# A change to a kernel

A Trainium2 kernel in raw Bass. Each change is traced through the code before it is run; then its result is given, and at the end why.

## The inputs

The reference program's inputs, by name, type and shape:

~~~text
x: float32 [8, 100, 512]
ctx_1024: float32 [8, 722, 512]
L0_attn_Wi: float32 [512, 512]
L0_attn_bi: float32 [512]
L0_attn_Wg: float32 [512, 512]
L0_attn_bg: float32 [512]
L0_attn_Wo: float32 [512, 512]
L0_attn_bo: float32 [512]
L0_xattn_gamma_media: float32 [512]
L0_xattn_beta_media: float32 [512]
L0_xattn_gamma_lat: float32 [512]
L0_xattn_beta_lat: float32 [512]
L0_xattn_Wq: float32 [512, 1024]
L0_xattn_bq: float32 [1024]
L0_xattn_Wkv: float32 [512, 2048]
L0_xattn_bkv: float32 [2048]
L0_xattn_Wo: float32 [1024, 512]
L0_xattn_bo: float32 [512]
L0_ffn_Wr: float32 [512, 8]
L0_ffn_br: float32 [8]
L0_ffn_W1: float32 [8, 512, 2048]
L0_ffn_W2: float32 [8, 2048, 512]
~~~

## The kernel

This version passes the check below. Parts that the changes do not touch are left out, as marked.

~~~python
from contextlib import ExitStack
import numpy as np
import concourse.bass as bass
from concourse import mybir
from concourse.alu_op_type import AluOpType as ALU
F32 = mybir.dt.float32
F32R = mybir.dt.float32r
I32 = mybir.dt.int32
ACT = mybir.ActivationFunctionType
AX = mybir.AxisListType.X
B, T, D = 8, 100, 512
MEDIA = 722
HEADS, DH = 8, 128
INNER = HEADS * DH
FFN, E = 2048, 8
P = 128
ND = D // P
NTOK = B * T
EPS = 1e-5
HALF = 4
HT = HALF * T
MC = -(-MEDIA // P)
KC = MC + 1
# ... lines 24 to 29 stand in the diff
RLAST = ROWS - (RT - 1) * P
GROUPS = [[0, 1], [2, 3], [4, 5, 6]]
GW = 2 * P + RLAST
TILE = 128
# ... lines 34 to 40 stand in the diff
def rows_of(tile):
    return RLAST if tile == RT - 1 else P
def segments(group):
    lo = group[0] * P
    hi = min(ROWS, (group[-1] + 1) * P)
    out = []
    while lo < hi:
        end = min(hi, (lo // T + 1) * T)
# ... lines 49 to 51 left out
class Chain:
    def __init__(self, eng, sem):
        self.eng, self.sem, self.n, self.turn, self.per = eng, sem, 0, None, 0
    def add(self, ins):
        ins.then_inc(self.sem, 1)
        self.n += 1
        return ins
    def join(self):
        v = self.n if self.turn is None else self.turn * self.per + self.n
        self.eng.wait_ge(self.sem, v)
# ... lines 62 to 66 left out
    def again(self):
        assert self.n - self.start == self.per, (self.n - self.start, self.per)
        self.n, self.turn = self.start, None
class Ring:
    def __init__(self, banks, read, begin):
        self.banks, self.read, self.begin, self.n, self.turn, self.per = banks, read, begin, 0, 0, 0
    def at(self, turn, per, first):
        assert per % 2 == 0
# ... lines 75 to 86 left out
class Memory:
    def __init__(self, nc):
        self.nc = nc
        self.at = -(-nc.sbuf_base // 64) * 64
        self.end = nc.sbuf_usable_end
        self.placed = []
    def __call__(self, name, shape, dtype=F32):
        size = int(np.prod(shape[1:])) * 4
        t = self.nc.alloc_sbuf_tensor_at(name, shape, dtype, offset=self.at)
        self.placed.append((t, self.at))
        self.at += -(-size // 64) * 64
        assert self.at <= self.end, (name, self.at, self.end)
        return t
    def over(self, other, name, shape, dtype=F32):
        at = [at for t, at in self.placed if t is other][0]
        return self.nc.alloc_sbuf_tensor_at(name, shape, dtype, offset=at)
def build(nc, a, out):
    mem = Memory(nc)
    ctx = ExitStack()
    def sem(name):
        return ctx.enter_context(nc.semaphore(name))
    bank = [ctx.enter_context(nc.psum_tensor(f"bank{k}", [P, 512], F32)) for k in range(8)]
    def dram(name, shape, dtype=F32):
        return nc.dram_tensor(name, shape, dtype, kind="Internal").ap()
    d_ln = dram("scr_latents", (B, T, D))
    d_x1 = dram("scr_x1", (B, T, D))
    d_q = dram("scr_q", (B, P, ROWS))
    d_c = dram("scr_c", (B, ROWS))
# ... lines 115 to 122 left out
    raw_at = mem.at
    raw = mem("raw", [P, KC, D])
    mvr = mem("mvr", [P, MC, 2])
    rsr = mem("rsr", [P, MC])
    brb = mem("brb", [P, E])
    rec = mem("rec", [P, B + 1, NREC])
    str_ = mem("str_", [P, MC, 6])
# ... lines 130 to 136 left out
    before = mem("before", [P, P])
    ones = mem("ones", [P, P])
    base = mem.at
    wk = mem("wk", [P, HEADS, D])
    wv = mem("wv", [P, ND, INNER])
    wo = mem("wo", [P, HEADS, D])
    base_b = mem.at
    xn_h = mem("xn_h", [P, KC, D], F32R)
# ... lines 145 to 152 stand in the diff
    zt = mem("zt", [P, ND, GW])
    qb = mem("qb", [P, ROWS])
    ot = mem("ot", [P, ROWS])
    x1b = mem("x1b", [P, D])
    x2b = mem("x2b", [P, D])
    x3b = mem("x3b", [P, D])
    x3t = mem("x3t", [P, ND, T])
    cqn = mem("cqn", [P, RT])
    cq = mem("cq", [P, RT])
    stx = mem("stx", [P, 6])
    rbuf = mem("rbuf", [P, NREC])
# ... lines 164 to 169 stand in the diff
    w3_h = [mem(f"w3_h{k}", [P, ND, D], F32R) for k in range(3)]
    w3_l = [mem.over(w3[k], f"w3_l{k}", [P, ND, D], F32R) for k in range(3)]
    crow = mem.over(w3_h[1], "crow", [P, HEADS, HALF, T])
    mem.at = base_b
    xin = mem("xin", [P, B, D])
    xh = mem("xh", [P, B, D])
    hs = mem("hs", [P, ND, NTOK])
# ... lines 177 to 183 left out
    mem.at -= HEADS * HALF * T * 4
# ... lines 185 to 198 left out
    mem.at = base
# ... lines 200 to 209 left out
    after = mem.at
    mem.at = raw_at
# ... lines 212 to 216 left out
    mem.at = after
# ... lines 218 to 242 left out
    s_x = [sem(f"s_xin{b}") for b in range(B)]
    s_w3 = [sem(f"s_w3_{k}") for k in range(3)]
    s_id, s_wk = sem("s_id"), sem("s_wk")
    s_wil = sem("s_wil")
    s_ca, s_wq, s_wb, s_cc, s_zout = sem("s_ca"), sem("s_wq"), sem("s_wb"), sem("s_cc"), sem("s_zout")
    s_dve, s_act, s_pool = sem("s_dve"), sem("s_act"), sem("s_pool")
    s_mva, s_rsa, s_xha, s_tpa, s_tea = sem("s_mva"), sem("s_rsa"), sem("s_xha"), sem("s_tpa"), sem("s_tea")
    s_wa, s_wah, s_wal, s_tha, s_hsh, s_hsl = (sem(n) for n in ("s_wa", "s_wah", "s_wal", "s_tha", "s_hsh", "s_hsl"))
    s_lnout, s_bqs, s_padq, s_padp = sem("s_lnout"), sem("s_bqs"), sem("s_padq"), sem("s_padp")
    s_ugp, s_ugs, s_hsc, s_xr = sem("s_ugp"), sem("s_ugs"), sem("s_hsc"), sem("s_xr")
    s_op, s_x1, s_lnr, s_x1r = sem("s_op"), sem("s_x1"), sem("s_lnr"), sem("s_x1r")
    s_tpl, s_tel, s_qp, s_qe, s_out_a = sem("s_tpl"), sem("s_tel"), sem("s_qp"), sem("s_qe"), sem("s_out_a")
    s_qout = [sem("s_qout0"), sem("s_qout1")]
    s_apart = sem("s_apart")
    s_rawz, s_lat = sem("s_rawz"), sem("s_lat")
    s_cp, s_ce, s_cout = sem("s_cp"), sem("s_ce"), sem("s_cout")
    s_raw, s_rawfree, s_mvr, s_rsr, s_apr, s_ln = (sem(n) for n in (
        "s_raw", "s_rawfree", "s_mvr", "s_rsr", "s_apr", "s_ln"))
    s_qb, s_qbfree, s_x1l, s_x1free, s_x2, s_x2out, s_cq, s_cqfree = (sem(n) for n in (
        "s_qb", "s_qbfree", "s_x1l", "s_x1free", "s_x2", "s_x2out", "s_cq", "s_cqfree"))
    s_tb, s_zb = sem("s_tb"), sem("s_zb")
# ... lines 264 to 269 stand in the diff
    s_w = [sem(f"s_w{k}") for k in range(4)]
    s_wh, s_wl, s_wl2, s_vused = sem("s_wh"), sem("s_wl"), sem("s_wl2"), sem("s_vused")
    s_gat, s_gfree, s_x3g, s_xtp, s_xth, s_xtl = (sem(n) for n in (
        "s_gat", "s_gfree", "s_x3g", "s_xtp", "s_xth", "s_xtl"))
    s_hp, s_gelu, s_htp, s_hth, s_htl, s_yp, s_yo, s_out, s_yofree = (sem(n) for n in (
        "s_hp", "s_gelu", "s_htp", "s_hth", "s_htl", "s_yp", "s_yo", "s_out", "s_yofree"))
    def bc(vec, n, parts=P):
# ... lines 277 to 291 left out
    TB0, HI0 = KC + 2, KC + 2 * ND + 2
    TB_USES = KC + 2 * RT + 1
    ZB_USES = 3 * (ND + 1) + 1
    HI_USES = KC + 2 * ND + 2 * RT
    qbank = [bank[2], bank[3], bank[0], bank[1]]
    s_pair = [(bank[0], bank[1]), (bank[2], bank[3])]
# ... lines 298 to 305 left out
            if chain:
                chain.leave(B - 1)
        body(B - 1, [e for e in plan if e[0][-1] != "+"])
    def steps(run, b, events):
        for what, k in events:
            if what[-1] == "+":
                run(b + 1, [(what[:-1], k)])
# ... lines 313 to 319 stand in the diff
    norms += [("A", 2), ("A", 3), ("B", 2), ("B", 3), ("C", 2), ("C", 3)]
    norms += [("H", b) for b in range(HALF, B)]
    obank = [bank[6], bank[7], bank[0], bank[1], bank[2], bank[3], bank[6], bank[7]]
    stds = [e for e in norms if e[0] in "AB"]
    slot_plan = [("M", 0), ("W", 0), ("M", 1), ("H", 0), ("W", 1), ("M", 2), ("H", 1), ("W", 2), ("O", 0), ("W", 3),
                 ("G", 1), ("M", 3), ("H", 2), ("W", 4), ("O", 1), ("X", 1), ("H", 3), ("W", 5), ("O", 2), ("W", 6),
                 ("O", 3), ("R", 0), ("K", 1), ("W", 7)]
# ... lines 327 to 330 left out
    def slots(eng, body, chain=None, per=0):
# ... lines 332 to 338 left out
        def expert(e):
            at = (lambda r: ctl[0:1, r, e:e + 1]) if isinstance(e, int) else (lambda r: ctl[0:1, r, bass.ds(e, 1)])
            n0 = eng.value_load(at(0), min_val=0, max_val=NSLOT - 2)
            n1 = eng.value_load(at(1), min_val=0, max_val=NSLOT - 2)
# ... lines 343 to 356 left out
    def split_products(pe, dest, pairs, start, stop):
        n = len(pairs)
        for k, ((lh, ll), (rh, rl)) in enumerate(pairs):
            pe.matmul(dest, lh, rh, start=start and k == 0, stop=False)
            pe.matmul(dest, lh, rl, start=False, stop=False)
            last = pe.matmul(dest, ll, rh, start=False, stop=stop and k == n - 1)
        return last
    with ctx:
        block = ctx.enter_context(nc.Block())
        @block.sync
        def _(sp):
            def load_queries(b):
                sp.dma_start(qb[:], d_q[b]).then_inc(s_qb, 16)
            def load_bias_rows(b):
                m = (RT - 1) * P
                sp.dma_start(cqn[:, 0:RT - 1], d_c[b, 0:m].rearrange("(i p) -> p i", p=P),
                             allow_slow_non_contiguous=True).then_inc(s_cq, 16)
                sp.dma_start(cqn[0:RLAST, RT - 1:RT], d_c[b, m:ROWS].rearrange("(p o) -> p o", o=1)).then_inc(s_cq, 16)
# ... lines 375 to 377 left out
                       (ab[:], a["ab"]), (bq[:], a["bq"]), (gl[:], bc(a["gl"], D)), (bl[:], bc(a["bl"], D)),
                       (box[:], bc(a["bo_x"], D)), (gm[:], bc(a["gm"], D)), (bm[:], bc(a["bm"], D)), (bk[:], a["bk"])]
            assert len(loads_a) - 2 == N_CA
            for dst, src in loads_a[:2]:
                sp.dma_start(dst, src).then_inc(s_id, 16)
            for k, name in enumerate(("WiT", "WgT", "WoT")):
                sp.dma_start(w3[k][:], a[name].rearrange("(c p) n -> p c n", p=P)).then_inc(s_w3[k], 16)
# ... lines 385 to 390 stand in the diff
                sp.dma_start(raw[0:MLAST, MC - 1, :], a["ctx"][b, (MC - 1) * P:MEDIA, :]).then_inc(s_raw, 16)
            sp.wait_ge(s_rawz, 1)
            load_context(0, 0)
            sp.dma_start(wq[:], a["Wq"].rearrange("(c p) n -> p c n", p=P)).then_inc(s_wq, 16)
            loads_c = [(desc[:], a["desc"]), (eid[:], a["eid"]), (tokv[0:T, :], a["tokv"]),
                       (before[:], a["before"]), (ones[:], a["ones"]), (ones8[:], a["ones"][:, 0:E]),
                       (inner[:], a["inner"]), (sizes[:], a["sizes"]),
                       (iota[:], a["iota"]), (brb[:], bc(a["br"], E)), (bv[:], a["bv"]),
                       (wr[:], a["Wr"].rearrange("(c p) e -> p c e", p=P))]
            for dst, src in loads_c:
                sp.dma_start(dst, src).then_inc(s_cc, 16)
            assert len(loads_c) == N_CC
            sp.wait_ge(s_op, B)
            sp.dma_start(wk[:], a["WkT"].rearrange("(h p) d -> p h d", p=P)).then_inc(s_wk, 16)
            for b in range(B):
# ... lines 406 to 412 stand in the diff
                    load_queries(0)
                for bb in range(HALF):
                    sp.dma_start(d_q[half * HALF + bb].rearrange("p (h t) -> p h t", h=HEADS), qa[:, :, bb, :]
                                 ).then_inc(s_qout[half], 16)
                sp.wait_ge(s_ce, HEADS * (half + 1))
                for bb in range(HALF):
                    b = half * HALF + bb
                    sp.dma_start(d_c[b:b + 1, :].rearrange("o (h t) -> o h t", h=HEADS), crow[0:1, :, bb, :]
                                 ).then_inc(s_cout, 16)
                if not half:
                    for b in range(B):
                        sp.wait_ge(s_x1r, b + 1)
                        sp.dma_start(d_x1[b], xin[0:T, b, :]).then_inc(s_out_a, 16)
# ... lines 426 to 430 left out
            sp.wait_ge(s_out_a, 16 * B)
            sp.dma_start(d_tok[NTOK:NTOK + 1, :], x2b[0:1, :]).then_inc(s_zout, 16)
            sp.dma_start(x1b[0:T, :], d_x1[0]).then_inc(s_x1l, 16)
            sp.wait_ge(s_zout, 16)
            sp.sem_inc(s_x2out, 16)
            def batch(b, events):
                more = ("T+", 0) in events
# ... lines 438 to 444 stand in the diff
                    load_bias_rows(b + 1)
                else:
                    sp.wait_ge(s_qbfree, B)
                    load_weights(0, 0, range(2))
                    sp.wait_ge(s_vused, 1)
                    load_weights(0, 0, range(2, 4))
                sp.wait_ge(s_x2, b + 1)
# ... lines 452 to 468 left out
        def _(pool):
            ch = Chain(pool, s_pool)
            pool.memset(raw[:], 0.0).then_inc(s_rawz, 1)
            def inv_std(dst, var, n, parts, made, at, done):
                pool.wait_ge(made, at)
# ... lines 474 to 481 left out
            def rows_std(turn):
                inv_std(rsr[:], mvr[:, :, 1], MC, P, s_mvr, turn + 1, s_rsr)
            def norm_rows(turn):
                for c in range(MC):
                    r = MLAST if c == MC - 1 else P
                    pool.wait_ge(s_apr, turn * MC + c + 1)
                    ch.add(pool.tensor_tensor(raw[0:r, c, :], raw[0:r, c, :], gm[0:r, :], ALU.mult))
                    ch.join()
                    ch.add(pool.tensor_tensor(raw[0:r, c, :], raw[0:r, c, :], bm[0:r, :], ALU.add))
# ... lines 491 to 494 left out
            def low_weight(k):
                pool.wait_ge(s_wah, k + 1)
                pool.tensor_tensor(weights_a(k, w3_l, wq_l), weights_a(k, w3, wq), weights_a(k, w3_h, wq_h).bitcast(F32),
                                   ALU.subtract).then_inc(s_wil, 1)
# ... lines 499 to 508 left out
            for n, (what, g) in enumerate(stds):
                k, bs = 1 + "AB".index(what), slice(2 * g, 2 * g + 2)
# ... lines 511 to 517 left out
                ch.add(pool.tensor_scalar(rsx[0:T, 1:2], rsx[0:T, 0:1], EPS, 0.0, ALU.add, ALU.add))
                ch.join()
                ch.add(pool.tensor_tensor(rbuf[0:T, 1:2], rsx[0:T, 1:2], phalf[0:T, 0:1], ALU.pow))
                ch.join()
                pool.sem_inc(s_rsx, 1)
            def run(b, events):
                for what, k in events:
                    if what == "R" and k == 0:
# ... lines 526 to 533 stand in the diff
                    elif what == "L" and k == 0:
                        rows_std(b)
                        norm_rows(b)
            run(0, first)
            batches(pool, lambda b, events: steps(run, b, events), ch, POOL_B)
            router_std(B)
            for q in range(2, 4):
                pool.wait_ge(s_wh, q + 1)
                pool.tensor_tensor(wsl[q][:], stage[q][:], wsh[q][:].bitcast(F32), ALU.subtract).then_inc(s_wl2, 1)
# ... lines 543 to 569 left out
        def _(pe):
# ... lines 571 to 578 left out
            for e in range(ND):
                for w in range(2):
                    pe.wait_ge((s_wil, s_wal)[w], 1)
                    for half in range(2):
# ... lines 583 to 586 left out
                        cols = slice(half * HT, (half + 1) * HT)
                        split_products(
                            pe, bank[n % 4][:, 0:HT],
                            [((w3_h[w][:, c, e * P:(e + 1) * P], w3_l[w][:, c, e * P:(e + 1) * P]),
                              (xa_h[:, c, cols], xa_l[:, c, cols])) for c in range(ND)], True, True).then_inc(s_ugp, 1)
                        n += 1
            pe.wait_ge(s_wil, 2)
            for b, chunks in ([(0, [0, 1, 2]), (1, [0, 1, 2]), (0, [3]), (1, [3])]
# ... lines 595 to 600 left out
                cols = slice(b * T, (b + 1) * T)
                last = split_products(pe, obank[b][0:T, :],
                                      [((hs_h[:, c, cols], hs_l[:, c, cols]), (w3_h[2][:, c, :], w3_l[2][:, c, :]))
# ... lines 604 to 607 left out
            def latents(half):
                for bb in range(HALF):
                    b = half * HALF + bb
# ... lines 611 to 618 left out
            for half in range(2):
                pe.wait_ge(s_tel, HALF * (half + 1))
                for h in range(HEADS):
                    n = half * HEADS + h
# ... lines 623 to 626 left out
                    cols = slice(half * HT, (half + 1) * HT)
                    split_products(
                        pe, bank[n % 4][:, 0:HT],
                        [((wq_h[:, c, h * P:(h + 1) * P], wq_l[:, c, h * P:(h + 1) * P]),
                          (xa_h[:, c, cols], xa_l[:, c, cols])) for c in range(ND)], True, True).then_inc(s_qp, 1)
                if not half:
                    latents(1)
                for h in range(HEADS):
                    n = half * HEADS + h
# ... lines 636 to 644 left out
            tb, zb = rings()
            for s in s_zread:
                pe.sem_inc(s, 1)
            def apart():
                pe.sem_inc(s_apart, 1)
            def run(b, events):
                for what, k in events:
# ... lines 652 to 658 stand in the diff
                        if r < P:
                            apart()
                        for c in range(ND):
                            last = pe.transpose(t[:, c * P:c * P + r], raw[0:r, k, c * P:(c + 1) * P], ident[0:r, 0:r])
                        last.then_inc(s_tb, 1)
                    elif what == "Q":
                        dc, hg = k // 2, k % 2
                        if k == 0:
                            pe.wait_ge(s_qb, b * 16 + 16)
                        if k >= 4:
                            pe.wait_ge(s_qread, b * 2 * ND + k - 3)
                        elif not isinstance(b, int) or b > 0:
                            pe.wait_ge(s_exp, b * RT - (k < 2))
                        for hh in range(4):
                            h = hg * 4 + hh
                            last = pe.matmul(qbank[k % 4][:, hh * T:(hh + 1) * T], wk[:, h, dc * P:(dc + 1) * P],
                                             qb[:, h * T:(h + 1) * T], start=True, stop=True)
                        last.then_inc(s_qp2, 1)
                    elif what == "S":
                        if k == 0:
                            tb.all_read(pe)
                            pe.wait_ge(s_qread, (b + 1) * 2 * ND)
                        elif k >= 2:
# ... lines 682 to 692 stand in the diff
                        pe.wait_ge(s_p, b * RT + k + 1)
                        r = rows_of(k)
                        for chunks in (range(0, 4), range(4, KC)):
                            tb.free(pe)
                            t, _, _ = tb.take()
                            if r < P:
                                apart()
                            for n, c in enumerate(chunks):
                                last = pe.transpose(t[:, n * P:n * P + r], pr[k % 3][0:r, c * P:(c + 1) * P],
                                                    ident[0:r, 0:r])
                            last.then_inc(s_tb, 1)
                    elif what == "Z":
                        g, dc = k
                        if k == (0, 0):
                            pe.wait_ge(s_xnl, b * KC + KC)
                        if dc == 0:
                            tb.all_read(pe)
# ... lines 710 to 720 stand in the diff
                        z, _, _ = zb.take()
                        for h, c0, c1 in segments(GROUPS[k]):
                            for dc in range(ND):
                                last = pe.matmul(z[:, c0 - lo:c1 - lo], wv[:, dc, h * P:(h + 1) * P],
                                                 zt[:, dc, c0 - lo:c1 - lo], start=dc == 0, stop=dc == ND - 1)
                        last.then_inc(s_zb, 1)
                    elif what == "Y":
# ... lines 728 to 732 left out
                        last.then_inc(s_zb, 1)
# ... lines 734 to 748 left out
            def batch(b, events):
                tb.at(b, TB_USES, TB0)
                zb.at(b, ZB_USES, 0)
# ... lines 752 to 772 left out
            def slot(n, e, last):
                for what, k in slot_plan:
                    if what == "X":
                        tokens(n + 1)
                    elif what == "M":
# ... lines 778 to 783 left out
                        split_products(
# ... lines 785 to 793 left out
                    elif what == "O":
# ... lines 795 to 799 left out
                        last = split_products(
# ... lines 801 to 807 left out
        def _(act):
            def high_weight(k):
                act.wait_ge((s_w3 + [s_wq, s_wq])[k], 16)
                act.copy(weights_a(k, w3_h, wq_h), weights_a(k, w3, wq)).then_inc(s_wah, 1)
            high_weight(0)
            high_weight(1)
            for b in range(B):
                act.wait_ge(s_tpa, b + 1)
                act.copy(xa_h[:, :, b * T:(b + 1) * T], bank[b][:, 0:ND * T].rearrange("p (c t) -> p c t", c=ND)
# ... lines 817 to 820 left out
            for e in range(ND):
                if e >= 2:
                    act.wait_ge(s_hsc, e - 1)
                for w, dst in enumerate((ug, gg)):
                    for half in range(2):
                        act.wait_ge(s_ugp, n + 1)
                        act.activation(dst[e % 2][:, half * HT:(half + 1) * HT], bank[n % 4][:, 0:HT],
                                       (ACT.Identity, ACT.Sigmoid)[w], bias=ab[:, w, e:e + 1]).then_inc(s_ugs, 1)
# ... lines 829 to 832 left out
                act.copy(hs_h[:, e, :], hs[:, e, :]).then_inc(s_hsh, 1)
# ... lines 834 to 837 left out
            def latents(half):
                for b in range(half * HALF, (half + 1) * HALF):
                    act.wait_ge(s_tpl, b + 1)
                    act.copy(xa_h[:, :, b * T:(b + 1) * T], tbank[b % 2][:, 0:ND * T].rearrange("p (c t) -> p c t", c=ND)
                             ).then_inc(s_tha, 1)
            latents(0)
            for half in range(2):
                for h in range(HEADS):
                    n = half * HEADS + h
                    act.wait_ge(s_qp, n + 1)
                    if half and not h:
                        act.wait_ge(s_qout[0], 16 * HALF)
                        act.wait_ge(s_cout, 16 * HALF)
                    act.activation(qa[:, h, :, :].rearrange("p b t -> p (b t)"), bank[n % 4][:, 0:HT], ACT.Identity,
                                   bias=bqs[:, h:h + 1], scale=float(DH) ** -0.5).then_inc(s_qe, 1)
                if not half:
                    latents(1)
                for h in range(HEADS):
                    n = half * HEADS + h
                    act.wait_ge(s_cp, n + 1)
                    act.copy(crow[0:1, h, :, :].rearrange("p b t -> p (b t)"), zbank[n % 2][0:1, 0:HT]
                             ).then_inc(s_ce, 1)
            act.wait_ge(s_out_a, 16 * B)
            act.wait_ge(s_lnout, 16 * B)
            tb, zb = rings()
            def run(b, events):
                for what, k in events:
                    if what == "T":
                        t, _, n = tb.take()
                        act.wait_ge(s_tb, n)
                        c0, w = tcols(k)
# ... lines 869 to 875 stand in the diff
                        act.copy(qt_h[:, dc, hg * 4 * T:(hg + 1) * 4 * T], qbank[k % 4][:, 0:4 * T]).then_inc(s_hi, 1)
# ... lines 877 to 891 stand in the diff
                        col = (k - g[0]) * P
                        for chunks in (range(0, 4), range(4, KC)):
                            t, _, u = tb.take()
                            act.wait_ge(s_tb, u)
                            n = len(chunks)
                            act.copy(pt_h[:, chunks[0]:chunks[0] + n, col:col + r],
                                     t[:, 0:n * P].rearrange("p (c q) -> p c q", c=n)[:, :, 0:r]).then_inc(s_hi, 1)
                    elif what == "Z":
                        g, dc = k
                        w = sum(rows_of(i) for i in GROUPS[g])
                        z, read, n = zb.take()
                        act.wait_ge(s_zb, n)
                        act.copy(zt[:, dc, 0:w], z[:, 0:w]).then_inc(read, 1)
                    elif what in ("V", "Y"):
                        zb.take()
                    elif what == "R" and k == 2:
                        t, _, n = tb.take()
                        act.wait_ge(s_tb, n)
                        act.copy(x3t[:], t[:, 0:ND * T].rearrange("p (c t) -> p c t", c=ND)).then_inc(s_x3t, 1)
            def batch(b, events):
                tb.at(b, TB_USES, TB0)
                zb.at(b, ZB_USES, 0)
# ... lines 914 to 916 left out
            def high_weights(e, q):
                act.wait_ge(s_w[q % 4], e * 32 + 16 * (q // 4) + 16)
                act.copy(wsh[q][:], stage[q % 4][:]).then_inc(s_wh, 1)
            def tokens(n):
                act.wait_ge(s_xtp, n + 1)
                act.copy(xg_h[:], bank[4][:].rearrange("p (c t) -> p c t", c=ND)).then_inc(s_xth, 1)
            def slot(n, e, last):
                for what, k in slot_plan:
# ... lines 925 to 934 left out
                    elif what == "H":
                        act.wait_ge(s_htp, n * NF + k + 1)
                        act.copy(ht_h[k % 2][:], bank[2 + k % 2][:].rearrange("p (c t) -> p c t", c=4)
# ... lines 938 to 948 left out
        def _(dve):
# ... lines 950 to 957 left out
            def rows_stats(turn):
                dve.wait_ge(s_raw, turn * 32 + 32)
                for c in range(MC):
                    r = MLAST if c == MC - 1 else P
                    ch.add(dve.bn_stats(str_[0:r, c, :], raw[0:r, c, :]))
                ch.join()
                dve.sem_inc(s_apart, 1)
                for c in range(MC):
                    r = MLAST if c == MC - 1 else P
                    ch.add(dve.bn_aggr(mvr[0:r, c, :], str_[0:r, c, :]))
                tally(s_mvr)
            def rows_norm(turn):
                dve.wait_ge(s_rsr, turn + 1)
                for c in range(MC):
                    r = MLAST if c == MC - 1 else P
                    dve.tensor_scalar(raw[0:r, c, :], raw[0:r, c, :], mvr[0:r, c, 0:1], rsr[0:r, c:c + 1],
                                      ALU.subtract, ALU.mult).then_inc(s_apr, 1)
            def low(dst, src, high):
                return dve.tensor_tensor(dst, src, high.bitcast(F32), ALU.subtract)
            def low_weight(k):
                dve.wait_ge(s_wah, k + 1)
                low(w3_l[k][:], w3[k][:], w3_h[k][:]).then_inc(s_wal, 1)
            def low_rows(b, n, src, done):
                dve.wait_ge(s_tha, n + 1)
                part = (slice(None), slice(None), slice(b * T, (b + 1) * T))
                low(xa_l[part], src[:, 0:ND * T].rearrange("p (c t) -> p c t", c=ND), xa_h[part]
# ... lines 984 to 994 left out
            for b in range(B):
                dve.tensor_scalar(xh[0:T, b, :], xin[0:T, b, :], mva[0:T, 0, b, 0:1], rsa[0:T, 0, b:b + 1],
                                  ALU.subtract, ALU.mult).then_inc(s_xha, 1)
# ... lines 998 to 1001 left out
            ch.add(dve.tensor_scalar(bqs[:], bq[:], float(DH) ** -0.5, None, ALU.mult))
            tally(s_bqs)
            for e in range(ND):
                g, u = gg[e % 2], ug[e % 2]
                dve.wait_ge(s_ugs, 4 * e + 4)
                ch.add(dve.tensor_scalar(og[:], g[:], -1.0, 1.0, ALU.mult, ALU.add))
                ch.join()
                ch.add(dve.tensor_tensor(u[:], u[:], og[:], ALU.mult))
                ch.add(dve.memset(g[:].rearrange("p (b t) -> p b t", b=B)[:, :, 0:1], 0.0))
                ch.join()
                dve.tensor_tensor_scan(hs[:, e, :], g[:], u[:], 0.0, ALU.mult, ALU.add).then_inc(s_hsc, 1)
                dve.wait_ge(s_hsh, e + 1)
                low(hs_l[:, e, :], hs[:, e, :], hs_h[:, e, :]).then_inc(s_hsl, 1)
                if e < 2:
                    (rows_stats, rows_norm)[e](0)
            for what, g in norms:
# ... lines 1018 to 1030 left out
                elif what == "B":
                    dve.wait_ge(s_rsa, stds.index(("A", g)) + 2)
                    for b in bs:
                        ch.add(dve.tensor_scalar(xh[0:T, b, :], xin[0:T, b, :], mva[0:T, 1, b, 0:1],
                                                 rsa[0:T, 1, b:b + 1], ALU.subtract, ALU.mult))
# ... lines 1036 to 1042 left out
                elif what == "C":
                    dve.wait_ge(s_rsa, stds.index(("B", g)) + 2)
                    for b in bs:
                        ch.add(dve.scalar_tensor_tensor(xh[0:T, b, :], xh[0:T, b, :], mva[0:T, 2, b, 0:1], gl[0:T, :],
                                                        ALU.subtract, ALU.mult))
                    ch.join()
                    for b in bs:
                        dve.scalar_tensor_tensor(xh[0:T, b, :], xh[0:T, b, :], rsa[0:T, 2, b:b + 1], bl[0:T, :],
                                                 ALU.mult, ALU.add).then_inc(s_lnr, 1)
                elif what == "H":
                    low_rows(g, B + g, tbank[g % 2], s_tel)
# ... lines 1054 to 1061 stand in the diff
            def high_part():
                hi[0] += 1
                dve.wait_ge(s_hi, hi[1] * HI_USES + hi[0])
            def low_weights(e, q):
                dve.wait_ge(s_wh, e * NW + q + 1)
                low(wsl[q][:], stage[q % 4][:], wsh[q][:]).then_inc(s_wl, 1)
            def run(b, events):
                for what, k in events:
                    if what == "T":
                        t, read, _ = tb.take()
                        high_part()
                        c0, w = tcols(k)
                        low(xt_l[:, :, c0:c0 + w], t[:].rearrange("p (c n) -> p c n", c=ND)[:, :, 0:w],
                            xt_h[:, :, c0:c0 + w]).then_inc(read, 1)
                    elif what == "Q":
# ... lines 1077 to 1107 stand in the diff
                        g = [g for g in GROUPS if k in g][0]
                        col = (k - g[0]) * P
                        for chunks in (range(0, 4), range(4, KC)):
                            t, read, _ = tb.take()
                            high_part()
                            n = len(chunks)
                            part = (slice(None), slice(chunks[0], chunks[0] + n), slice(col, col + r))
                            low(pt_l[part], t[:, 0:n * P].rearrange("p (c q) -> p c q", c=n)[:, :, 0:r],
                                pt_h[part]).then_inc(read, 1)
                    elif what == "Z":
                        zb.take()
                    elif what == "V":
                        lo = GROUPS[k][0] * P
                        z, read, n = zb.take()
                        dve.wait_ge(s_zb, n)
# ... lines 1123 to 1128 left out
                    elif what == "Y":
# ... lines 1130 to 1133 left out
                        dve.wait_ge(s_zb, n)
# ... lines 1135 to 1151 left out
                    elif what == "R" and k == 1:
                        dve.wait_ge(s_rsx, b + 1)
                        ch.add(dve.tensor_scalar(x3b[0:T, :], x2b[0:T, :], rbuf[0:T, 0:1], rbuf[0:T, 1:2],
                                                 ALU.subtract, ALU.mult))
# ... lines 1156 to 1166 left out
            def batch(b, events):
                tb.at(b, TB_USES, TB0)
                zb.at(b, ZB_USES, 0)
                hi[0], hi[1] = HI0, b
                steps(run, b, events)
            split_at = first.index(("S", 0))
            run(0, first[:split_at])
            dve.wait_ge(s_qout[1], 16 * HALF)
            for k in range(3):
                ch.add(dve.memset(pr[k][:], 0.0))
            tally(s_padp)
            run(0, first[split_at:])
            batches(dve, batch, ch, DVE_B)
            run(B, [("R", k) for k in range(4)])
            ch.join()
            dve.wait_ge(s_x2out, 16 * (B + 1))
            t = slice(0, T)
            be = "p b e -> p (b e)"
            lg = rec[t, 1:B + 1, 2:NREC]
            ch.add(dve.reduce_max(lmx[t, :], lg, AX))
# ... lines 1187 to 1189 left out
            ch.add(dve.tensor_tensor(eq[t].rearrange(be), eq[t].rearrange(be), desc[t].rearrange(be), ALU.mult))
            ch.join()
            ch.add(dve.reduce_max(kmx[t, :], eq[t], AX))
# ... lines 1193 to 1196 left out
            ch.add(dve.tensor_tensor_scan(upto[:].rearrange("p e b -> p (e b)"), inner[:].rearrange("p e b -> p (e b)"),
                                          bank[1][:, 0:B * E], 0.0, ALU.mult, ALU.add))
# ... lines 1199 to 1204 left out
            ch.add(dve.tensor_tensor(tmp[t], tmp[t], oh[t], ALU.mult))
            ch.add(dve.reduce_sum(ovc[:], cmp_[:].rearrange("p j e -> p e j"), AX))
            ch.join()
            ch.add(dve.reduce_sum(rank[t, :], tmp[t], AX))
# ... lines 1209 to 1212 left out
            ch.add(dve.reduce_sum(jt[t, :], cmr[t].rearrange("p j b -> p b j"), AX))
            ch.add(dve.tensor_tensor_scan(ove[:], ones8[:], ovc[:], 0.0, ALU.mult, ALU.add))
            ch.join()
            ch.add(dve.tensor_tensor(ovb[:], ove[:], ovc[:], ALU.subtract))
            ch.add(dve.tensor_tensor(slot_of[:, 1, :], ove[:], eid[:, 0, :], ALU.add))
            ch.add(dve.scalar_tensor_tensor(pin[t, :], jt[t, :], -float(TILE), rank[t, :], ALU.mult, ALU.add))
# ... lines 1219 to 1223 left out
            ch.add(dve.tensor_tensor(tmp[t], oh[t], slot_of[t, 0:1, :].broadcast_to([T, B, E]), ALU.mult))
            ch.join()
            ch.add(dve.reduce_sum(pb[t, :], tmp[t], AX))
# ... lines 1227 to 1235 left out
            ch.add(dve.tensor_tensor(ohv[t], ohs[t].unsqueeze(2).broadcast_to([T, B, 4, NSLOT]),
                                     vals[t].unsqueeze(3).broadcast_to([T, B, 4, NSLOT]), ALU.mult))
# ... lines 1238 to 1250 left out
            def norm_tokens(n):
# ... lines 1252 to 1254 left out
                ch.add(dve.tensor_scalar(x3g[:], gat[:], cur[:, 1:2], cur[:, 2:3], ALU.subtract, ALU.mult))
# ... lines 1256 to 1260 left out
            def split_tokens(n):
                dve.wait_ge(s_xth, n + 1)
                low(xg_l[:], bank[4][:].rearrange("p (c t) -> p c t", c=ND), xg_h[:]).then_inc(s_xtl, 1)
            def slot(n, e, last):
                for what, k in slot_plan:
# ... lines 1266 to 1276 left out
                    elif what == "H":
                        dve.wait_ge(s_hth, n * NF + k + 1)
                        low(ht_l[k % 2][:], bank[2 + k % 2][:].rearrange("p (c t) -> p c t", c=4), ht_h[k % 2][:]
                            ).then_inc(s_htl, 1)
                    elif what == "R":
                        dve.wait_ge(s_yp, n * NF + NF)
                        dve.wait_ge(s_yofree, n + 1)
                        dve.scalar_tensor_tensor(yo[:], bank[6][:], pg[:], x2g[:], ALU.mult, ALU.add
# ... lines 1285 to 1292 left out
def kernel(**inputs):
# ... lines 1294 to 1297 left out
    arrays = {
# ... lines 1299 to 1311 left out
        "desc": np.broadcast_to(np.arange(E, 0, -1, dtype=np.float32), (P, B, E)).copy(),
        "eid": np.broadcast_to(np.arange(E, dtype=np.float32), (P, B, E)).copy(),
        "tokv": np.arange(-NTOK, 0, dtype=np.float32).reshape(B, T).T.copy(),
        "before": np.triu(np.ones((P, P), np.float32), 1) - np.float32(1),
        "inner": np.broadcast_to((np.arange(B) > 0).astype(np.float32), (P, E, B)).copy(),
        "sizes": np.broadcast_to(TILE * np.arange(1, NOV + 1, dtype=np.float32), (P, NOV)).copy(),
        "ones": np.ones((P, P), np.float32),
        "iota": np.broadcast_to(np.arange(P, dtype=np.float32), (P, P)).copy(),
# ... lines 1320 to 1329 left out
~~~

## The check

Each version is built for the chip and then run in the instruction-level simulator with its race detector on. The run must end, and the outputs must be finite and agree with the reference within bounds. A version can fail by a data race, a semaphore race, a deadlock, NaN or inf, wrong values, a read of memory that it has not written, or a refusal by the build. The simulator fills memory that was never written with NaN and refuses most reads of bytes that still belong to an earlier tile. The race detector takes semaphore waits and drains, with what follows from them, as order. Queue order serves between TensorE's matmuls and transposes, except in the row-tile case below; on another engine it does not order a compute instruction's write after an earlier compute instruction's read, whatever the distance. It also counts as data races, when nothing orders them, two engines on one PSUM bank and 32-partition quadrant, reads included; two matmuls from different row tiles of one tiling mode into one bank and quadrant; and two Pool instructions in which different Q7 cores both read or both write the same 16 partitions, the cores being counted from each operand's start partition. A wait on an engine's compute instruction covers its earlier compute instructions. Most reads of SBUF or PSUM bytes last written under another tensor's name are refused, padding included.

## Change 1, to the kernel above

~~~diff
--- before.py
+++ after.py
@@ -24,6 +24,10 @@
 MLAST = MEDIA - (MC - 1) * P
 KEYS = MEDIA + T
 KPAD = KC * P
+LAT0 = P - MLAST
+KLAST = KEYS - (KC - 1) * P
+DUP = P // 2
+assert 0 < LAT0 < T and KLAST <= DUP
 SH = [412, KEYS - 412]
 ROWS = HEADS * T
 RT = -(-ROWS // P)
@@ -34,7 +38,7 @@
 NOV = NTOK // TILE
 NSLOT = E + NOV + 1
 N_CA, N_WB, N_CC = 9, 2, 12
-POOL_B, DVE_B = 4 + 2 * MC, 56
+POOL_B, DVE_B = 4 + 2 * MC, 58
 FC = 512
 NF = FFN // FC
 NREC = 2 + E
@@ -145,8 +149,8 @@
     xn_l = mem("xn_l", [P, KC, D], F32R)
     xt_h = mem("xt_h", [P, ND, KEYS + 2], F32R)
     xt_l = mem("xt_l", [P, ND, KEYS + 2], F32R)
-    qt_h = mem("qt_h", [P, ND, RT * P], F32R)
-    qt_l = mem("qt_l", [P, ND, RT * P], F32R)
+    qt_h = mem("qt_h", [P, ND, ROWS + RLAST], F32R)
+    qt_l = mem("qt_l", [P, ND, ROWS - RLAST], F32R)
     pr = [mem(f"pr{k}", [P, KPAD]) for k in range(3)]
     pt_h = mem("pt_h", [P, KC, GW], F32R)
     pt_l = mem("pt_l", [P, KC, GW], F32R)
@@ -164,6 +168,7 @@
     mvx = mem("mvx", [P, 2])
     rsx = mem("rsx", [P, 2])
     smx = mem("smx", [P, 6])
+    sl = [mem(f"sl{k}", [P, SH[k]]) for k in range(2)]
     rsm = mem("rsm", [P, 8])
     mem.at = base
     w3 = [mem(f"w3_{k}", [P, ND, D]) for k in range(3)]
@@ -264,6 +269,7 @@
     s_tread, s_zread = [sem("s_tread0"), sem("s_tread1")], [sem("s_zread0"), sem("s_zread1")]
     s_hi, s_xnh, s_xnl, s_s, s_nb, s_exp, s_p, s_qp2, s_qread = (sem(n) for n in (
         "s_hi", "s_xnh", "s_xnl", "s_s", "s_nb", "s_exp", "s_p", "s_qp2", "s_qread"))
+    s_slc = sem("s_slc")
     s_mvx, s_rsx, s_x3, s_x3t, s_lp = (sem(n) for n in ("s_mvx", "s_rsx", "s_x3", "s_x3t", "s_lp"))
     s_lm, s_gate, s_oh, s_rk, s_ohv, s_tp, s_idx, s_ctl = (sem(n) for n in (
         "s_lm", "s_gate", "s_oh", "s_rk", "s_ohv", "s_tp", "s_idx", "s_ctl"))
@@ -313,7 +319,7 @@
             else:
                 run(b, [(what, k)])
     def tcols(c):
-        return (c * P, min(P, MEDIA - c * P)) if c < MC else (MEDIA, T)
+        return c * P, min(P, KEYS - c * P)
     def weights_a(k, three, q):
         return three[k][:] if k < 3 else q[:, (k - 3) * ND // 2:(k - 2) * ND // 2, :]
     norms = [("A", 0), ("A", 1), ("B", 0), ("B", 1), ("C", 0), ("C", 1)] + [("H", b) for b in range(HALF)]
@@ -385,6 +391,10 @@
                 if k == 1:
                     for dst, src in loads_a[2:]:
                         sp.dma_start(dst, src).then_inc(s_ca, 16)
+            def load_latents(b):
+                sp.dma_start(raw[MLAST:P, MC - 1, :], d_ln[b, 0:LAT0, :]).then_inc(s_lat, 16)
+                for at in (0, DUP):
+                    sp.dma_start(raw[at:at + KLAST, MC, :], d_ln[b, LAT0:T, :]).then_inc(s_lat, 16)
             def load_context(b, turn):
                 sp.dma_start(raw[:, 0:MC - 1, :], a["ctx"][b, 0:(MC - 1) * P, :].rearrange("(c p) d -> p c d", p=P)
                              ).then_inc(s_raw, 16)
@@ -406,7 +416,7 @@
                 sp.wait_ge(s_lnr, b + 1)
                 sp.dma_start(d_ln[b], xh[0:T, b, :]).then_inc(s_lnout, 16)
             sp.wait_ge(s_lnout, 16 * B)
-            sp.dma_start(raw[0:T, MC, :], d_ln[0]).then_inc(s_lat, 16)
+            load_latents(0)
             for half in range(2):
                 sp.wait_ge(s_qe, HEADS * (half + 1))
                 if half:
@@ -438,7 +448,7 @@
                 if more:
                     sp.wait_ge(s_rawfree, b + 1)
                     load_context(b + 1, b + 1)
-                    sp.dma_start(raw[0:T, MC, :], d_ln[b + 1]).then_inc(s_lat, 16)
+                    load_latents(b + 1)
                     sp.wait_ge(s_qbfree, b + 1)
                     load_queries(b + 1)
                     sp.wait_ge(s_cqfree, b + 1)
@@ -526,8 +536,13 @@
                         router_std(b)
                     elif what == "X":
                         pool.wait_ge(s_xnh, b * KC + k + 1)
-                        pool.tensor_tensor(xn_l[:, k, :], raw[:, k, :], xn_h[:, k, :].bitcast(F32), ALU.subtract
-                                           ).then_inc(s_xnl, 1)
+                        if k < KC - 1:
+                            pool.tensor_tensor(xn_l[:, k, :], raw[:, k, :], xn_h[:, k, :].bitcast(F32), ALU.subtract
+                                               ).then_inc(s_xnl, 1)
+                        else:
+                            part = (slice(DUP, P), k, slice(None))
+                            pool.tensor_tensor(xn_l[part], raw[part], xn_l[part].bitcast(F32), ALU.subtract
+                                               ).then_inc(s_xnl, 1)
                         if k == KC - 1:
                             pool.wait_ge(s_xnl, b * KC + KC)
                             pool.sem_inc(s_rawfree, 1)
@@ -652,7 +667,7 @@
                     if what == "T":
                         if k == 0:
                             pe.wait_ge(s_ln, b + 1)
-                            pe.wait_ge(s_lat, b * 16 + 16)
+                            pe.wait_ge(s_lat, b * 48 + 48)
                         tb.free(pe)
                         t, _, _ = tb.take()
                         r = tcols(k)[1]
@@ -682,11 +697,19 @@
                             pe.wait_ge(s_exp, b * RT + k - 1)
                         at = 0
                         for half in range(2):
-                            last = split_products(
-                                pe, s_pair[k % 2][half][:, 0:SH[half]],
-                                [((qt_h[:, c, k * P:(k + 1) * P], qt_l[:, c, k * P:(k + 1) * P]),
-                                  (xt_h[:, c, at:at + SH[half]], xt_l[:, c, at:at + SH[half]])) for c in range(ND)],
-                                True, True)
+                            cols = slice(at, at + SH[half])
+                            if k < RT - 1:
+                                last = split_products(
+                                    pe, s_pair[k % 2][half][:, 0:SH[half]],
+                                    [((qt_h[:, c, k * P:(k + 1) * P], qt_l[:, c, k * P:(k + 1) * P]),
+                                      (xt_h[:, c, cols], xt_l[:, c, cols])) for c in range(ND)], True, True)
+                            else:
+                                for c in range(ND):
+                                    both = qt_h[:, c, k * P:k * P + 2 * RLAST]
+                                    pe.matmul(s_pair[k % 2][half][0:2 * RLAST, 0:SH[half]], both, xt_h[:, c, cols],
+                                              start=c == 0, stop=False)
+                                    last = pe.matmul(s_pair[k % 2][half][0:2 * RLAST, 0:SH[half]], both, xt_l[:, c, cols],
+                                                     start=False, stop=c == ND - 1)
                             at += SH[half]
                         last.then_inc(s_s, 1)
                     elif what == "PT":
@@ -710,11 +733,13 @@
                         w = sum(rows_of(i) for i in GROUPS[g])
                         zb.free(pe)
                         z, _, _ = zb.take()
+                        d = slice(dc * P, (dc + 1) * P)
                         split_products(
-                            pe, z[:, 0:w],
-                            [((xn_h[:, c, dc * P:(dc + 1) * P], xn_l[:, c, dc * P:(dc + 1) * P]),
-                              (pt_h[:, c, 0:w], pt_l[:, c, 0:w])) for c in range(KC)],
-                            True, True).then_inc(s_zb, 1)
+                            pe, z[:, 0:w], [((xn_h[:, c, d], xn_l[:, c, d]), (pt_h[:, c, 0:w], pt_l[:, c, 0:w]))
+                                            for c in range(KC - 1)], True, False)
+                        pe.matmul(z[:, 0:w], xn_l[:, KC - 1, d], pt_h[:, KC - 1, 0:w], start=False, stop=False)
+                        pe.matmul(z[:, 0:w], xn_h[:, KC - 1, d], pt_l[:, KC - 1, 0:w], start=False, stop=True
+                                  ).then_inc(s_zb, 1)
                     elif what == "V":
                         lo = GROUPS[k][0] * P
                         zb.all_read(pe)
@@ -869,7 +894,11 @@
                         act.copy(xt_h[:, :, c0:c0 + w], t[:].rearrange("p (c n) -> p c n", c=ND)[:, :, 0:w]
                                  ).then_inc(s_hi, 1)
                     elif what == "X":
-                        act.copy(xn_h[:, k, :], raw[:, k, :]).then_inc(s_xnh, 1)
+                        if k < KC - 1:
+                            act.copy(xn_h[:, k, :], raw[:, k, :]).then_inc(s_xnh, 1)
+                        else:
+                            act.copy(xn_h[0:DUP, k, :], raw[0:DUP, k, :])
+                            act.copy(xn_l[:, k, :], raw[:, k, :]).then_inc(s_xnh, 1)
                     elif what == "Q":
                         dc, hg = k // 2, k % 2
                         act.wait_ge(s_qp2, b * 2 * ND + k + 1)
@@ -877,15 +906,23 @@
                     elif what == "S":
                         if k == 0:
                             act.wait_ge(s_padp, 1)
+                        if k == RT - 1:
+                            act.wait_ge(s_s, b * RT + k + 1)
+                            for half in range(2):
+                                act.copy(sl[half][0:RLAST, 0:SH[half]], s_pair[k % 2][half][RLAST:2 * RLAST, 0:SH[half]]
+                                         ).then_inc(s_slc, 1)
                         act.wait_ge(s_nb, b * RT + k + 1)
+                        m = rows_of(k)
                         p, (s0, s1) = pr[k % 3], s_pair[k % 2]
-                        nb = smx[:, 4 + k % 2:5 + k % 2]
-                        cut = MEDIA - SH[0]
-                        r = rsm[:, 4 * (k % 2):4 * (k % 2) + 3]
-                        act.activation(p[:, 0:SH[0]], s0[:, 0:SH[0]], ACT.Exp, bias=nb, accum_out=r[:, 0:1])
-                        act.activation(p[:, SH[0]:MEDIA], s1[:, 0:cut], ACT.Exp, bias=nb, accum_out=r[:, 1:2])
-                        act.activation(p[:, MC * P:MC * P + T], s1[:, cut:SH[1]], ACT.Exp, bias=nb,
-                                       accum_out=r[:, 2:3]).then_inc(s_exp, 1)
+                        if k == RT - 1:
+                            s0, s1 = sl
+                        nb = smx[0:m, 4 + k % 2:5 + k % 2]
+                        o, tail = 4 * (k % 2), SH[1] - KLAST
+                        act.activation(p[0:m, 0:SH[0]], s0[0:m, 0:SH[0]], ACT.Exp, bias=nb, accum_out=rsm[0:m, o:o + 1])
+                        act.activation(p[0:m, SH[0]:KEYS], s1[0:m, 0:SH[1]], ACT.Exp, bias=nb,
+                                       accum_out=rsm[0:m, o + 1:o + 2])
+                        act.activation(p[0:m, MC * P + DUP:MC * P + DUP + KLAST], s1[0:m, tail:SH[1]], ACT.Exp, bias=nb
+                                       ).then_inc(s_exp, 1)
                     elif what == "PT":
                         r = rows_of(k)
                         g = [g for g in GROUPS if k in g][0]
@@ -1054,8 +1091,7 @@
             dve.wait_ge(s_qe, 2 * HEADS)
             ch.add(dve.memset(x2b[:], 0.0))
             ch.add(dve.memset(cqn[:], 0.0))
-            ch.add(dve.memset(qt_h[:, :, ROWS:RT * P].bitcast(F32), 0.0))
-            ch.add(dve.memset(qt_l[:, :, ROWS:RT * P].bitcast(F32), 0.0))
+            ch.add(dve.memset(xn_h[DUP:P, KC - 1, :].bitcast(F32), 0.0))
             tally(s_padq)
             tb, zb = rings()
             hi = [0, 0]
@@ -1077,31 +1113,46 @@
                         dc, hg = k // 2, k % 2
                         high_part()
                         cols = slice(hg * 4 * T, (hg + 1) * 4 * T)
-                        low(qt_l[:, dc, cols], qbank[k % 4][:, 0:4 * T], qt_h[:, dc, cols]).then_inc(s_qread, 1)
+                        if hg:
+                            n = 4 * T - RLAST
+                            low(qt_h[:, dc, ROWS:ROWS + RLAST], qbank[k % 4][:, n:4 * T], qt_h[:, dc, ROWS - RLAST:ROWS])
+                            cols = slice(4 * T, ROWS - RLAST)
+                        else:
+                            n = 4 * T
+                        low(qt_l[:, dc, cols], qbank[k % 4][:, 0:n], qt_h[:, dc, cols]).then_inc(s_qread, 1)
                         if k == 2 * ND - 1:
                             dve.sem_inc(s_qbfree, 1)
                             dve.wait_ge(s_cq, b * 32 + 32)
                             ch.add(dve.tensor_copy(cq[:], cqn[:]))
                             tally(s_cqfree)
                     elif what == "S":
-                        dve.wait_ge(s_s, b * RT + k + 1)
                         s0, s1 = s_pair[k % 2]
-                        ch.add(dve.reduce_max(smx[:, 0:1], s0[:, 0:SH[0]], AX))
-                        ch.add(dve.reduce_max(smx[:, 1:2], s1[:, 0:SH[1]], AX))
+                        m = rows_of(k)
+                        if k < RT - 1:
+                            dve.wait_ge(s_s, b * RT + k + 1)
+                        else:
+                            for half in range(2):
+                                dve.wait_ge(s_slc, b * 2 + half + 1)
+                                part = (slice(0, RLAST), slice(0, SH[half]))
+                                ch.add(dve.tensor_tensor(sl[half][part], s_pair[k % 2][half][part], sl[half][part], ALU.add))
+                            ch.join()
+                            s0, s1 = sl
+                        ch.add(dve.reduce_max(smx[0:m, 0:1], s0[0:m, 0:SH[0]], AX))
+                        ch.add(dve.reduce_max(smx[0:m, 1:2], s1[0:m, 0:SH[1]], AX))
                         ch.join()
-                        c = cq[:, k:k + 1]
-                        ch.add(dve.scalar_tensor_tensor(smx[:, 2:3], smx[:, 0:1], smx[:, 1:2], c, ALU.max, ALU.add))
+                        c = cq[0:m, k:k + 1]
+                        ch.add(dve.scalar_tensor_tensor(smx[0:m, 2:3], smx[0:m, 0:1], smx[0:m, 1:2], c, ALU.max, ALU.add))
                         ch.join()
-                        dve.tensor_tensor(smx[:, 4 + k % 2:5 + k % 2], c, smx[:, 2:3], ALU.subtract
+                        dve.tensor_tensor(smx[0:m, 4 + k % 2:5 + k % 2], c, smx[0:m, 2:3], ALU.subtract
                                           ).then_inc(s_nb, 1)
                     elif what == "N":
                         dve.wait_ge(s_exp, b * RT + k + 1)
-                        o = 4 * (k % 2)
-                        ch.add(dve.reduce_sum(rsm[:, o + 3:o + 4], rsm[:, o:o + 3], AX))
+                        o, m = 4 * (k % 2), rows_of(k)
+                        ch.add(dve.reduce_sum(rsm[0:m, o + 3:o + 4], rsm[0:m, o:o + 2], AX))
                         ch.join()
-                        ch.add(dve.reciprocal(rsm[:, o + 3:o + 4], rsm[:, o + 3:o + 4]))
+                        ch.add(dve.reciprocal(rsm[0:m, o + 3:o + 4], rsm[0:m, o + 3:o + 4]))
                         ch.join()
-                        dve.tensor_scalar(pr[k % 3][:], pr[k % 3][:], rsm[:, o + 3:o + 4], None, ALU.mult
+                        dve.tensor_scalar(pr[k % 3][0:m, :], pr[k % 3][0:m, :], rsm[0:m, o + 3:o + 4], None, ALU.mult
                                           ).then_inc(s_p, 1)
                     elif what == "PT":
                         r = rows_of(k)
~~~

### Trace

1. The hunks, in order.
- Constants: MC = 6, MLAST = 82, KC = 7, KEYS = 822, so LAT0 = 46, KLAST = 54, DUP = 64. RLAST = 32, ROWS = 800, RT = 7, SH = [412, 410].
- `DVE_B` goes from 56 to 58.
- `qt_h` becomes 832 columns and `qt_l` 768; `sl` is new; `s_slc` is new.
- `tcols` changes its split: chunk 5 is (640, 128) and chunk 6 is (768, 54).
- `load_latents`: three DMAs into `raw` chunks 5 and 6, on `s_lat`; two call sites.
- Pool X for k = 6 works in place on `xn_l[64:128]`.
- PE: `s_lat` becomes 48 per batch, tile 6 of S becomes a 64-row stacked product, and chunk 6 of Z becomes two matmuls.
- ACT: X for k = 6, S with copies out of PSUM into `sl`, and a duplicated exp.
- DVE: the two `qt` pad memsets go and a memset of `xn_h[64:128, 6]` arrives; Q, S and N are edited.

2. Latent loads. Context fills `raw[0:82, 5]`, latents 0..45 fill `raw[82:128, 5]`, and latents 46..99 fill `raw[0:54, 6]` and `raw[64:118, 6]`. Rows 54..63 and 118..127 of chunk 6 keep the zeros of `pool.memset(raw[:], 0.0)`, under the same name. Three DMAs of 16 give 48 per batch, which matches `pe.wait_ge(s_lat, b * 48 + 48)` for b = 0 (48), 3 (192) and 7 (384). `norm_rows` stops at row 82 of chunk 5, so the latents there stay untouched. Closed.

3. T and `xt`. Chunk 5 writes columns 640..767 and chunk 6 writes 768..821. S reads 0..411 and 412..821, so every column read has been written.

4. Q. For `hg` = 1, n = 400 - 32 = 368. The first `low` writes `qt_h[:, dc, 800:832]` from PSUM columns 368..399 minus `qt_h[768:800]`. The second writes `qt_l[400:768]` from PSUM columns 0..367. The second carries `s_qread`, which covers the first. Could the write to `qt_h[800:832]` overtake tile 6 of the previous batch on PE? `high_part()` waits for ACT's Q copy, which waited `s_qp2` from a PE instruction after that S. Closed.

5. Tile 6 of S. The stationary operand is `qt_h[:, c, 768:832]`, 64 columns; the output is rows 0..63 of banks 0 and 1. Rows 0..31 hold high query times both key parts, rows 32..63 low query times both. ACT copies rows 32..63 into `sl[0:32]`; DVE adds rows 0..31. Do ACT and DVE meet in one bank and quadrant? DVE waits `s_slc` = 2b + 1 before bank 0; ACT may then read bank 1, quadrant 1, while DVE reads bank 0, quadrant 0. They differ. The Trainium skill's PSUM page says different quadrants do not collide in any case.

6. Reuse of `sl`. ACT's next copy waits `s_s` of the next batch, whose PE product waited `s_exp`, so the previous exp reads are finished. DVE's earlier reads precede the `s_nb` that ACT waited on. Closed.

7. Chain count. Only the two `ch.add(dve.tensor_tensor(sl...))` calls are new within a batch, so 56 + 2 = 58. The memset lies before the batches. Closed.

8. Softmax and Z arithmetic. `accum_out` covers 412 + 410 keys, and `reduce_sum` reads those two columns. The duplicate exp fills `pr` columns 832..885; 822..831 and 886..895 keep their zero from the memset. In Z, `xn_l` chunk 6 is high over low and meets the duplicated `pt_h`, giving high·high + low·high; `xn_h` chunk 6 is high over zero and meets `pt_l`. The three products are right.

9. Pool X for k = 6. Its operands start at partition 64, so core 0 serves 64..79, where the preceding full-height X had core 4. Between k = 5 and k = 6 the printed line is `pool.wait_ge(s_xnh, b * KC + k + 1)`, a wait on ACT, not on Pool. Does ACT's X depend on Pool's X for k = 5? No printed line makes it so. The check counts different cores reading or writing the same 16 partitions as a race. The event plan is left out, so another event with a join could sit between. This stays a probable fault.

10. The new memset: `ch.add(dve.memset(xn_h[DUP:P, KC - 1, :].bitcast(F32), 0.0))`. What else lives at those bytes? `xn_h` is placed at `base_b`. Later `mem.at = base_b` and `xin = mem("xin", [P, B, D])` start at the same address. Chunk 6 of `xn_h` is bytes 6·2048 = 12288..14335 of that region, which is exactly `xin[:, 6, :]`. Partitions 64..99 are real token rows.

11. Who still uses `xin[:, 6, :]`? SP issues `sp.dma_start(d_x1[b], xin[0:T, b, :]).then_inc(s_out_a, 16)` for b = 0..7, in half 0, after the `d_q` DMAs, `s_ce` ≥ 8 and the `d_c` DMAs. The memset must follow completion for b = 6.

12. Is it ordered? DVE's guard is `dve.wait_ge(s_qe, 2 * HEADS)`, 16. ACT's half-1 query copies waited `s_qp`, `s_qout[0]` ≥ 64 and `s_cout` ≥ 64. `s_qp` is raised by PE, and the other two belong to the `d_q` and `d_c` DMAs, issued before the `d_x1` ones, so they say nothing about the later reads of `xin`. The Trainium skill's DMA page makes the full completion increment the ordering an author has, and that is `s_out_a`.

13. Who waits `s_out_a`? ACT does, with `act.wait_ge(s_out_a, 16 * B)` after all its `s_qe` increments, just before it begins writing `xn_h`; SP waits for it too. DVE passes on `s_qe`, which ACT raised before that wait. Part of DVE's norms loop (1018 to 1030) is left out, but a DVE wait there on `s_out_a` would need the `d_x1` DMAs, issued only after half 0's queries; no printed line on DVE holds one. The removed memsets wrote `qt_h` and `qt_l` tails, well past these bytes, so the old guard did not have to cover `xin`.

14. Weighing. The arithmetic, counts and shapes close. The memset of `xn_h[64:128, 6]` writes over `xin[64:100, 6]` while the `d_x1` DMA that reads it is ordered by nothing DVE waited on; the detector would meet this before batch 0. The Pool core overlap of step 9 comes later and is the same kind of failure. Even if the DMA finishes first in simulated time, no ordering exists. The forecast is a data race.

Verdict before the run: it fails with a data race (chance of passing: 6 in 100).

### Result

The version failed with a data race.

~~~text
RaceCondition: Single-core race (core 0)
WRITE(xn_h_74) without proper synchronization with prior op READ(xin_112) that updates s_out_a to 112, but this WRITE only waited on s_out_a >= 0. The prior op is SDMA packets on HWDGE queue of SP (qSPDynamicHW) engines 0,1,2,3,4,5,6,7,8,9 (#63 on engine 0).
Prior Instruction I-282 :  SP DMACopy wait:S[s_x1r]>=7 out=[dt.float32@scr_x1_set+307200:[[512, 100], [1, 512]]] in=[dt.float32@xin_112_set+3072:[[4096, 100], [1, 512]]] queue=qSPDynamicHW mode=Copy oob_is_err=True cce_op=AluOpType.bypass single_packet=False ant_dge_precooked=True  update:S[s_out_a]+=16
Current Instruction I-4878 : DVE Memset out=[dt.float32@xn_h_74_set+232448:[[3584, 64], [1, 512]]] mode=Const constant=0  update:S[s_dve]++1
~~~

## Trying a fix

Steps 10 to 13 found this fault: DVE Memset I-4878 clears `xn_h_74` over `xin[64:100, 6]`, which I-282, the seventh `d_x1` DMA, reads until `s_out_a` is 112. DVE must wait for it. Step 9's Pool core overlap is mended too, by a wait on `s_xnl`.

~~~diff
--- before.py
+++ after.py
@@ -541,4 +541,5 @@
                                                ).then_inc(s_xnl, 1)
                         else:
+                            pool.wait_ge(s_xnl, b * KC + KC - 1)
                             part = (slice(DUP, P), k, slice(None))
                             pool.tensor_tensor(xn_l[part], raw[part], xn_l[part].bitcast(F32), ALU.subtract
@@ -1092,4 +1093,5 @@
             ch.add(dve.memset(x2b[:], 0.0))
             ch.add(dve.memset(cqn[:], 0.0))
+            dve.wait_ge(s_out_a, 16 * B)
             ch.add(dve.memset(xn_h[DUP:P, KC - 1, :].bitcast(F32), 0.0))
             tally(s_padq)
~~~

All eight `d_x1` DMAs add up to 128, and SP issues them before anything that needs this memset, so the DVE wait orders the reads and should close no cycle. The Pool wait asks for the six `s_xnl` increments that precede chunk 6 in each batch, so different cores are kept apart. Neither wait changes a chain count. The remaining risk is an overlay in left-out placement lines that moved with `qt_l`, or a Pool event there; a pass is likelier than not. Chance of passing: 77 in 100.

The patched version passed the check.

The run confirms the two waits together, in the simulator, not on a chip. The DVE wait cures the memset fault. The text before the run says that I-282 reads until `s_out_a` is 112, but all eight DMAs may be in flight on this one semaphore, so increments of the eighth can bring it to 112 before the seventh is done; only 128, which the patch waits for, shows that it is. The Pool wait was not tested alone, so its need is not proven; it gives up overlap between Pool's chunks 5 and 6. That the DVE wait closes no cycle leaned on left-out lines, such as the producer of `s_x1r`. The memset could also stand later, before `tally(s_padp)`, if it is still ordered after `s_out_a`.

## Why change 1 failed

The deciding rule is in the Trainium skill's DMA page: only the full completion increment shows that a DMA is done.

Before the change, the first printed write to `xn_h` was ACT's, behind `act.wait_ge(s_out_a, 16 * B)`, and DVE's removed memsets touched only the `qt` tails. A chip would be exposed too: an early memset could store zeros in rows 64 to 99 of `d_x1[6]` (not run).

The trace in hindsight. The forecast was right. Steps 10 to 13 decided it, and the message names the same pair, batch 6 included.

Three steps leaned on left-out lines. Step 4 took "a PE instruction after that S" from the unseen event plan; for k = 1 the printed wait is only `s_exp` at b·7 − 1. Step 13 argued about DVE's omitted norms loop; the ">= 0" in the message settles that no wait there covered the DMA. Step 9 called the Pool overlap "a probable fault": k = 5 puts cores 4 to 7 on partitions 64 to 127, k = 6 puts cores 0 to 3 there. The run of the change stopped before it could show that. The patched version orders the pair whatever the plan holds, because `pool.wait_ge(s_xnl, b * KC + KC - 1)` precedes the k = 6 instruction.

To carry over. When an initialising memset is added to a buffer placed over an earlier phase's tensor, compute which bytes of that tensor it covers and check that the write is ordered after every earlier use of them. The order may come from the writing engine's own wait or through another engine that waited; for a DMA, a wait on its semaphore must ask for its full completion count, or for the total where several DMAs may be in flight on that semaphore.
